# A change to a kernel

A Trainium2 kernel in raw Bass. Each change is traced through the code before it is run; then its result is given, and at the end why.

## The inputs

From the reference program:

~~~python
kernel_name = 'mk_dlrm_tower_d1_rec_r8_2d8ee4'
~~~

The reference program's inputs, by name, type and shape:

~~~text
dense_ctx: float32 [2048, 16]
ids: int32 [2048, 16]
tbl_0: float32 [12500, 16]
tbl_1: float32 [1250, 16]
tbl_2: float32 [1250, 16]
tbl_3: float32 [125000, 16]
tbl_4: float32 [1000, 16]
tbl_5: float32 [1250, 16]
tbl_6: float32 [12500, 16]
tbl_7: float32 [1000, 16]
tbl_8: float32 [12500, 16]
tbl_9: float32 [125000, 16]
tbl_10: float32 [1000, 16]
tbl_11: float32 [12500, 16]
tbl_12: float32 [1250, 16]
tbl_13: float32 [1000, 16]
tbl_14: float32 [125000, 16]
tbl_15: float32 [1000, 16]
r_x0: float32 [2048, 39, 16]
W_top1: float32 [272, 512]
b_top1: float32 [512]
W_top2: float32 [512, 256]
b_top2: float32 [256]
W_top3: float32 [256, 1]
L0_rec_w: float32 [16, 16, 16]
L0_rec_alpha: float32 [624, 16]
L0_rec_hv: float32 [16, 16, 1]
~~~

## The kernel

This version passes the check below. Parts that the changes do not touch are left out, as marked.

~~~python
from contextlib import ExitStack
import concourse.bass as bass
from concourse import mybir
B, F, S, D, K = 2048, 39, 16, 16, 16
P = 128
BT = 4
CH = BT * P
NCH = B // CH
# ... lines 9 to 14 stand in the diff
X_SLOTS = 5
VOCAB = [12500, 1250, 1250, 125000, 1000, 1250, 12500, 1000, 12500, 125000, 1000, 12500, 1250, 1000, 125000, 1000]
TP = 125
NEW = [[0, 1, 2, 3], [4, 5, 6], [7, 8, 9], [10, 11, 12, 13], [14, 15]]
HOT_FIRST = [[1], [4, 5], [7], [10, 12, 13], [15]]
HOT_LATER = [[1], [4, 5], [7], [10, 13], [15]]
HOT = sum(HOT_LATER, []) + [f for f in sum(HOT_FIRST, []) if f not in sum(HOT_LATER, [])]
N_LATER = len(sum(HOT_LATER, []))
N_HOT = len(HOT)
KT = {f: VOCAB[f] // TP for f in HOT}
KT_AT = {f: sum(KT[g] for g in HOT[:n]) for n, f in enumerate(HOT)}
KT_ALL = sum(KT.values())
H1, H2 = 512, 256
def _windows():
    found = []
    for ft in range(FT):
        fs = range(8 * ft, min(8 * ft + 8, F))
        found.append(next((base, inner) for base in range(S * D) for inner in range(4, 9)
                          if all(0 <= 256 * f // F - (base + 13 * (f % 8 // 2) + inner * (f % 2))
                                 and (256 * f + 255) // F - (base + 13 * (f % 8 // 2) + inner * (f % 2)) < CW
                                 for f in fs)))
    return found
WINDOWS = _windows()
# ... lines 38 to 52 stand in the diff
        for c, g in TABLES_0.get(slot, []):
            tables += [(c, f, slot) for f in (HOT_LATER if c else HOT_FIRST)[g]]
        wins += WINS_0.get(slot, [])
    return tables, wins
SEQ_TABLES, SEQ_WINS = _sequence()
def program(nc, t):
    fp32, bf16, fp16, i32 = mybir.dt.float32, mybir.dt.bfloat16, mybir.dt.float16, mybir.dt.int32
    ALU, ACT = mybir.AluOpType, mybir.ActivationFunctionType
    AX = mybir.AxisListType
    ctx = ExitStack()
    with ctx:
        def sb(name, shape, dt):
            return ctx.enter_context(nc.sbuf_tensor(name, shape, dt))
        def sem(name):
# ... lines 67 to 81 stand in the diff
        table = sb("table", [TP, KT_ALL, D], fp32)
        parts = sb("parts", [TP, KT_ALL, 3, D], bf16)
        ids_all = sb("ids_all", [P, B // P, S], i32)
# ... lines 85 to 124 stand in the diff
        gathered = [sem(f"gathered_{g}") for g in range(FT)]
        y_stored = sem("y_stored")
        ids_cast = sem("ids_cast")
        padded = sem("padded")
        v_made = sem("v_made")
        v_spread = sem("v_spread")
        alpha_split = sem("alpha_split")
        alpha_rest = sem("alpha_rest")
        ab_summed = sem("ab_summed")
        ab_kept = sem("ab_kept")
        ab_turned = sem("ab_turned")
# ... lines 136 to 141 stand in the diff
        gathers_begun = sem("gathers_begun")
        hot_made = sem("hot_made")
        hot_used = sem("hot_used")
        rows_kept = sem("rows_kept")
        e_spread = sem("e_spread")
        win_turned = sem("win_turned")
        win_kept = sem("win_kept")
        prod_made = sem("prod_made")
        z_summed = sem("z_summed")
        z_kept = sem("z_kept")
        h1_summed = sem("h1_summed")
        h1_made = sem("h1_made")
        h2_summed = sem("h2_summed")
# ... lines 155 to 161 stand in the diff
            return i * N_LATER + (len(SEQ_TABLES) - N_LATER + sum(HOT_LATER, []).index(f))
        def place_window(i, first, c, ft):
            if first:
                return SEQ_WINS.index((c, ft))
            return i * FT + (len(SEQ_WINS) - FT + ft)
        def hot_tables(i, first, slot):
            return [(c, f) for c, g in (TABLES_0 if first else TABLES_N).get(slot, [])
                    for f in (HOT_FIRST if c == 0 else HOT_LATER)[g]]
        def windows_of(first, slot):
            return (WINS_0 if first else WINS_N).get(slot, [])
# ... lines 172 to 174 left out
        def place_slot(first, c, f):
            return place_table(0, True, c, f) % 2 if first else sum(HOT_LATER, []).index(f) % 2
        def hot_free(i, first, c, f):
            if first:
                return place_table(0, True, c, f) - 1
            n = sum(HOT_LATER, []).index(f)
            return i * N_LATER + (len(SEQ_TABLES) - N_LATER + max(n - 1, 0))
        def group_of(f):
            return next(g for g in range(FT) if f in NEW[g])
        ab_bank = w_bank + o_bank
        turned_bank = [v_bank, z_bank[0], z_bank[1], w_bank[0], w_bank[1]]
        m_bank = [w_bank[2], w_bank[0], w_bank[1]]
        block = ctx.enter_context(nc.Block())
        @block.sync
# ... lines 189 to 220 stand in the diff
            with sp.Fori(0, NCH - 1) as i:
                for u in range(UNITS):
                    reload_x0(i, u)
            for u in range(UNITS - X_SLOTS):
                reload_x0(NCH - 1, u)
        @block.gpsimd
        def _(pool):
            def gathers(g, hot):
                for f in NEW[g]:
                    if f not in hot:
                        for bt in range(BT):
                            nc.gpsimd.indirect_dma_start(
                                out=e[:, bt, f * D:(f + 1) * D], out_offset=None, in_=t[f"tbl_{f}"][:, :],
                                in_offset=bass.IndirectOffsetOnAxis(ap=ids_now[:, bt, f:f + 1], axis=0)
# ... lines 235 to 237 left out
            def in_first(g):
                return 16 * BT * (len(NEW[g]) - len(HOT_FIRST[g]))
# ... lines 240 to 242 left out
            for g in range(FT):
                gathers(g, HOT_FIRST[g])
            def chunk_gathers(c, second):
                for g in range(FT):
                    fields = slice(NEW[g][0], NEW[g][-1] + 1)
                    pool.wait_ge(gathered[g], (c - 1) * per_chunk(g) + in_first(g))
                    pool.sem_inc(gathers_begun, 1)
                    nc.gpsimd.tensor_copy(ids_now[:, :, fields], ids_all[:, bass.ds(c * BT, BT), fields]).then_inc(ids_copied, 1)
# ... lines 251 to 256 left out
            with pool.Fori(2, NCH) as c:
                chunk_gathers(c, False)
        @block.vector
        def _(dve):
            def make_hot(i, first, c, f):
                at = place_table(i, first, c, f)
                slot = place_slot(first, c, f)
                if not first or at >= 2:
# ... lines 265 to 274 stand in the diff
                last.then_inc(hot_made, 1)
            def keep_rows(i, first, c, f):
                dve.wait_ge(hot_used, place_table(i, first, c, f) + 1)
                if not (first and c == 0):
                    dve.wait_ge(e_spread, spreads_that_read(i, first, group_of(f)))
                parts_ps = o_bank[place_slot(first, c, f)][:, 0:BT * 3 * D].rearrange("p (b s d) -> p b d s", b=BT, s=3)
                nc.vector.tensor_reduce(e[:, :, f * D:(f + 1) * D], parts_ps, AX.X, ALU.add).then_inc(rows_kept, 1)
            dve.wait_ge(in_ids_flat, 16)
            nc.vector.tensor_scalar(ids_half[:], ids_flat[:], 2048.0, None, ALU.min).then_inc(ids_cast, 1)
            nc.vector.memset(e[:, :, S * D:], 0.0).then_inc(padded, 1)
            dve.wait_ge(in_alpha, 16)
            for n in range(3):
                src = alpha[:] if n == 0 else alpha_r[:, n - 1, :, :]
                if n > 0:
                    dve.wait_ge(alpha_rest, n)
                nc.vector.tensor_copy(alpha_p[:, :, n, :], src).then_inc(alpha_split, 1)
                if n < 2:
                    dve.wait_ge(alpha_split, n + 1)
# ... lines 293 to 319 stand in the diff
                    pending.remove(item)
                    keep_rows(i, first, item[1], item[2])
            def make_tables(i, first, slot):
                for c, f in hot_tables(i, first, slot):
                    if first:
                        place = place_table(0, True, c, f)
                        keep_pending(i, first, lambda x: x[0] <= place - 2)
                    else:
# ... lines 328 to 354 stand in the diff
                if more:
                    keep_pending(i, first, lambda x: True)
            chunk_units(0, True, True)
            with dve.Fori(1, NCH - 1) as i:
                chunk_units(i, False, True)
# ... lines 360 to 386 stand in the diff
                begun = BT * (len(NEW[ft]) - len(HOT_FIRST[ft]))
                if not (first and c == 0):
                    begun = (i + 1) * (BT * (len(NEW[ft]) - len(HOT_LATER[ft]))) + begun
                act.wait_ge(gathered[ft], begun * 16)
                if first and c == 0:
                    act.wait_ge(padded, 1)
                else:
                    act.wait_ge(win_turned, place_window(0, True, 0, ft) + 1 if first
                                else (i - 1) * FT + (len(SEQ_WINS) - FT + ft) + 1)
                base, inner = WINDOWS[ft]
                for lo in range(2):
                    for bt in range(BT):
                        src = bass.AP(e, bt * EC + base + inner * lo, [[BT * EC, P], [13, 4], [0, 2], [1, CW]])
                        dst = bass.AP(e_cols, bt * FT * P + ft * P + 2 * CW * lo,
                                      [[BT * FT * P, P], [4 * CW, 4], [CW, 2], [1, CW]])
                        last = nc.scalar.copy(dst, src)
                last.then_inc(e_spread, 1)
# ... lines 404 to 458 stand in the diff
                        pe.wait_ge(rows_kept, hot_free(i, first, c, f))
                    half = place_slot(first, c, f)
                    for bt in range(BT):
                        for k in range(KT[f]):
                            last = nc.tensor.matmul(o_bank[half][:, bt * 3 * D:(bt + 1) * 3 * D],
                                                    onehot[:, half, k, bt * P:(bt + 1) * P],
                                                    parts[:, KT_AT[f] + k, :, :].rearrange("p s d -> p (s d)"),
                                                    start=k == 0, stop=k == KT[f] - 1)
                    last.then_inc(hot_used, 1)
            def turn_windows(i, first, slot):
                for c, ft in windows_of(first, slot):
                    at = place_window(i, first, c, ft)
                    pe.wait_ge(e_spread, at + 1)
# ... lines 472 to 478 stand in the diff
            for ft in range(FT):
                for d in range(D // 2):
                    last = nc.tensor.matmul(ab_bank[ft][:, d * 3 * K:(d + 1) * 3 * K], windows_c[:, ft, d, :],
                                            alpha_p[:, ft, :, :].rearrange("p s k -> p (s k)"), start=True, stop=True)
                last.then_inc(ab_summed, 1)
# ... lines 484 to 557 stand in the diff
    windows_c = np.zeros((P, FT, D // 2, 2, 8, CW), np.uint16)
    for f in range(F):
        for g in range(256):
            j, d = divmod(g, D)
            windows_c[(f % 8) * 16 + j, f // 8, d // 2, d % 2, f % 8, (256 * f + g) // F - window_start(f)] = 0x3F80
# ... lines 563 to 570 stand in the diff
    from concourse.bass_utils import run_bass_kernel_spmd
# ... lines 572 to 588 stand in the diff
    t = {name.removesuffix("_dram"): nc.dram_tensor(name, value.shape, mybir.dt.from_np(value.dtype), kind="ExternalInput").ap()
# ... lines 590 to 595 stand in the diff
~~~

## The check

Each version is built for the chip and then run in the instruction-level simulator with its race detector on. The run must end, and the outputs must be finite and agree with the reference within bounds. A version can fail by a data race, a semaphore race, a deadlock, NaN or inf, wrong values, a read of memory that it has not written, or a refusal by the build. The simulator fills memory that was never written with NaN and refuses most reads of bytes that still belong to an earlier tile. The race detector takes semaphore waits and drains, with what follows from them, as order. Queue order serves between TensorE's matmuls and transposes, except in the row-tile case below; on another engine it does not order a compute instruction's write after an earlier compute instruction's read, whatever the distance. It also counts as data races, when nothing orders them, two engines on one PSUM bank and 32-partition quadrant, reads included; two matmuls from different row tiles of one tiling mode into one bank and quadrant; and two Pool instructions in which different Q7 cores both read or both write the same 16 partitions, the cores being counted from each operand's start partition. A wait on an engine's compute instruction covers its earlier compute instructions. Most reads of SBUF or PSUM bytes last written under another tensor's name are refused, padding included.

## Change 1, to the kernel above

~~~diff
--- before.py
+++ after.py
@@ -9,6 +9,7 @@
 FT = (F + 7) // 8
 HP = D // 2
 QH = HP // 2
+HB = CH // 2
 UNITS = 2 * FT
 CW = 8
 ZW = 2 * K
@@ -38,15 +39,17 @@
 def window_start(f):
     base, inner = WINDOWS[f // 8]
     return base + 13 * (f % 8 // 2) + inner * (f % 2)
+AT_IDENT, AT_H_MASK, AT_K_MASK = 0, P, 3 * P
+N_CONSTS = 3 * P + K
 EC = max(window_start(f) for f in range(8 * FT)) + CW
-TABLES_0 = {-1: [(0, 0), (0, 1)], 0: [(0, 2)], 1: [(1, 0)], 2: [(0, 3)], 3: [(1, 1)], 4: [(0, 4)], 5: [(1, 2)],
+TABLES_0 = {-1: [(0, 0), (0, 1)], 0: [(0, 2)], 1: [(0, 3)], 2: [(0, 4)], 3: [(1, 0)], 4: [(1, 1)], 5: [(1, 2)],
             6: [(1, 3)], 7: [(1, 4)]}
-WINS_0 = {-1: [(0, 0)], 0: [(0, 1)], 2: [(0, 2)], 3: [(1, 0)], 4: [(0, 3)], 5: [(1, 1)], 6: [(0, 4)], 7: [(1, 2)],
+WINS_0 = {-1: [(0, 0)], 0: [(0, 1)], 1: [(0, 2)], 2: [(0, 3)], 3: [(0, 4)], 5: [(1, 0)], 6: [(1, 1)], 7: [(1, 2)],
           8: [(1, 3)], 9: [(1, 4)]}
-TABLES_N = {0: [(1, 0)], 2: [(1, 1)], 4: [(1, 2)], 5: [(1, 3)], 7: [(1, 4)]}
-WINS_N = {3: [(1, 0)], 5: [(1, 1)], 7: [(1, 2)], 8: [(1, 3)], 9: [(1, 4)]}
-TOWER_STEPS = [("layer1", m) for m in range(H1 // P)] + \
-              [("layer2", n, half) for n in range(H2 // P) for half in range(2)] + [("layer3",)]
+TABLES_N = {0: [(1, 0)], 2: [(1, 1)], 4: [(1, 2)], 6: [(1, 3)], 7: [(1, 4)]}
+WINS_N = {5: [(1, 0)], 6: [(1, 1)], 7: [(1, 2)], 8: [(1, 3)], 9: [(1, 4)]}
+TOWER_STEPS = [[("layer1", 0), ("layer1", 1)], [("layer1", 2), ("layer1", 3)], [("layer2", 0)], [("layer2", 1)],
+               [("layer3", 0)]]
 def _sequence():
     tables, wins = [], []
     for slot in range(-1, UNITS):
@@ -67,15 +70,15 @@
             return ctx.enter_context(nc.semaphore(name))
         banks = [ctx.enter_context(nc.psum_tensor(f"bank{n}", [P, 512], fp32)) for n in range(8)]
         z_bank, o_bank, v_bank, w_bank = banks[0:2], banks[2:4], banks[4], banks[5:8]
-        ident = sb("ident", [P, P], fp32)
-        h_mask = sb("h_mask", [P, 2 * P], fp32)
-        k_mask = sb("k_mask", [P, K], fp32)
+        consts = sb("consts", [P, N_CONSTS], fp32)
+        ident = consts[:, AT_IDENT:AT_IDENT + P]
+        h_mask = consts[:, AT_H_MASK:AT_H_MASK + 2 * P]
+        k_mask = consts[:, AT_K_MASK:AT_K_MASK + K]
         row_no = sb("row_no", [P, KT_ALL], fp32)
         alpha = sb("alpha", [P, FT, K], fp32)
         alpha_r = sb("alpha_r", [P, 2, FT, K], fp32)
         alpha_p = sb("alpha_p", [P, FT, 3, K], bf16)
-        w_dk = sb("w_dk", [P, 2, D], fp32)
-        hv_dk = sb("hv_dk", [P, 2], fp32)
+        w_hv = sb("w_hv", [P, 2, D + 1], fp32)
         v_dk = sb("v_dk", [P, 2, D], fp32)
         v_diag = sb("v_diag", [P, 2, 2 * P], fp32)
         m_w = sb("m_w", [P, FT, 2 * P], fp32)
@@ -85,40 +88,42 @@
         ids_now = sb("ids_now", [P, BT, S], i32)
         ids_flat = sb("ids_flat", [P, S * B // P], i32)
         ids_half = sb("ids_half", [P, S * B // P], fp16)
-        ids_b = sb("ids_b", [TP, N_LATER, B], fp16)
-        ids_b0 = sb("ids_b0", [TP, N_HOT - N_LATER, CH], fp16)
+        ids_b = sb("ids_b", [TP, N_LATER, B - CH], fp16)
+        ids_b0 = sb("ids_b0", [TP, N_HOT, CH], fp16)
         onehot = sb("onehot", [TP, 2, max(KT.values()), CH], bf16)
         e = sb("e", [P, BT, EC], fp32)
         e_cols = sb("e_cols", [P, BT, FT * P], fp32)
         e_win = sb("e_win", [P, FT, CH], fp32)
-        x0 = sb("x0", [P, X_SLOTS, QH * CH], fp32)
-        prod = sb("prod", [P, 2, QH * CH], fp32)
-        tower = sb("tower", [P, 8 * CH], fp32)
-        h1 = tower[:, 0:4 * CH].rearrange("p (a c) -> p a c", a=H1 // P)
-        h2 = tower[:, 4 * CH:6 * CH].rearrange("p (a c) -> p a c", a=H2 // P)
-        z_t = tower[:, 6 * CH:8 * CH].rearrange("p (a c) -> p a c", a=2)
+        x0 = sb("x0", [P, X_SLOTS, HP * HB], fp32)
+        prod = sb("prod", [P, 2, HP * HB], fp32)
+        tower = sb("tower", [P, FT * D // 4 * P + FT * P], fp32)
+        h1 = tower[:, 0:4 * HB].rearrange("p (a c) -> p a c", a=H1 // P)
+        h2 = tower[:, 4 * HB:6 * HB].rearrange("p (a c) -> p a c", a=H2 // P)
+        z_t = tower[:, 6 * HB:8 * HB].rearrange("p (a c) -> p a c", a=2)
         n_win = FT * D // 2 * P
         windows_c = tower[:, 0:n_win // 2].bitcast(bf16).rearrange("p (g d c) -> p g d c", g=FT, d=D // 2)
         ab = tower[:, n_win // 2:n_win // 2 + FT * P].rearrange("p (g c) -> p g c", g=FT)
+        rest_1 = sb("rest_1", [TP, 2, KT[HOT[0]], D], fp32)
         spare = x0[:, 3:5, :].rearrange("p a c -> p (a c)")
-        rest = [spare[0:TP, n * KT_ALL * D:(n + 1) * KT_ALL * D].rearrange("p (k d) -> p k d", d=D) for n in range(2)]
-        ab_t = spare[:, 2 * KT_ALL * D:2 * KT_ALL * D + FT * 2 * P].rearrange("p (g a c) -> p g a c", g=FT, a=2)
-        ctx_t = sb("ctx_t", [D, B], fp32)
+        n_rest = (KT_ALL - KT[HOT[0]]) * D
+        rest = [spare[0:TP, n * n_rest:(n + 1) * n_rest].rearrange("p (k d) -> p k d", d=D) for n in range(2)]
+        ab_t = spare[:, 2 * n_rest:2 * n_rest + FT * 2 * P].rearrange("p (g a c) -> p g a c", g=FT, a=2)
+        w1_ctx = sb("w1_ctx", [D, H1 + B], fp32)
         w1_z = sb("w1_z", [P, 2, H1], fp32)
-        w1_c = sb("w1_c", [D, H1], fp32)
         w2 = sb("w2", [P, H1 // P, H2], fp32)
-        w3 = sb("w3", [P, H2 // P], fp32)
-        b1 = sb("b1", [P, H1 // P], fp32)
-        b2 = sb("b2", [P, H2 // P], fp32)
-        y_row = sb("y_row", [1, CH], fp32)
+        b_w3 = sb("b_w3", [P, (H1 + 2 * H2) // P], fp32)
+        b1, b2, w3 = b_w3[:, 0:H1 // P], b_w3[:, H1 // P:(H1 + H2) // P], b_w3[:, (H1 + H2) // P:]
+        y_row = sb("y_row", [1, HB], fp32)
         in_ids = sem("in_ids")
         in_ids_flat = sem("in_ids_flat")
         ids_stored = sem("ids_stored")
-        in_ids_b = [sem(f"in_ids_b{n}") for n in range(N_HOT)]
+        in_ids_b0 = [sem(f"in_ids_b0_{n}") for n in range(2)]
+        in_ids_b = sem("in_ids_b")
         in_row_no = sem("in_row_no")
         in_small = sem("in_small")
         in_alpha = sem("in_alpha")
         in_win = sem("in_win")
+        in_table_1 = sem("in_table_1")
         in_tables = sem("in_tables")
         in_tower = sem("in_tower")
         in_x0 = [sem(f"in_x0_{slot}") for slot in range(X_SLOTS)]
@@ -136,6 +141,8 @@
         ab_t_kept = sem("ab_t_kept")
         m_summed = sem("m_summed")
         m_kept = sem("m_kept")
+        split_1 = sem("split_1")
+        rest_1_made = sem("rest_1_made")
         split = sem("split")
         rest_made = sem("rest_made")
         ids_copied = sem("ids_copied")
@@ -155,7 +162,8 @@
         h2_made = sem("h2_made")
         y_summed = sem("y_summed")
         y_kept = sem("y_kept")
-        N_SMALL_LOADS, N_TOWER_LOADS = 5, 7
+        N_SMALL_LOADS, N_TOWER_LOADS = 2, 4
+        HEAD = KT[HOT[0]]
         def place_table(i, first, c, f):
             if first:
                 return [s[:2] for s in SEQ_TABLES].index((c, f))
@@ -189,32 +197,29 @@
         def _(sp):
             def load_x0(unit, slot):
                 sp.dma_start(x0[:, slot, :], t["x0"][bass.ds(unit * 2 * CW, 2 * CW), :].unsqueeze(1).to_broadcast(
-                    [2 * CW, CW, QH * CH])).then_inc(in_x0[slot], 16)
+                    [2 * CW, CW, HP * HB])).then_inc(in_x0[slot], 16)
+            def ids_to_all(out, fields, rows):
+                return sp.dma_start(out, t["ids_half"][fields, rows].unsqueeze(0).to_broadcast(
+                    [TP, fields.stop - fields.start, rows.stop - rows.start]))
             sp.dma_start(ids_flat[:], t["ids_t"].rearrange("f (a b) -> (f a) b", b=S * B // P)).then_inc(in_ids_flat, 16)
+            sp.dma_start(windows_c, t["windows_c"].bitcast(bf16)).then_inc(in_win, 16)
             sp.dma_start(ids_all[:], t["ids"].rearrange("(t p) f -> p t f", p=P)).then_inc(in_ids, 16)
-            sp.dma_start(alpha[:], t["alpha"].rearrange("(g p) k -> p g k", p=P)).then_inc(in_alpha, 16)
-            sp.dma_start(windows_c, t["windows_c"].bitcast(bf16)).then_inc(in_win, 16)
             sp.wait_ge(ids_stored, 16)
-            for f in sum(HOT_FIRST, []):
-                n = HOT.index(f)
-                row = t["ids_half"][f:f + 1, :]
-                if n < N_LATER:
-                    sp.dma_start(ids_b[:, n, :], row.to_broadcast([TP, B])).then_inc(in_ids_b[n], 16)
-                else:
-                    sp.dma_start(ids_b0[:, n - N_LATER, :], row[:, 0:CH].to_broadcast([TP, CH])).then_inc(in_ids_b[n], 16)
-            for unit in range(3):
+            ids_to_all(ids_b0[:, 0:1, :], slice(0, 1), slice(0, CH)).then_inc(in_ids_b0[0], 16)
+            load_x0(0, 0)
+            ids_to_all(ids_b0[:, 1:, :], slice(1, N_HOT), slice(0, CH)).then_inc(in_ids_b0[1], 16)
+            for unit in range(1, 3):
                 load_x0(unit, unit)
-            sp.dma_start(w1_z[:], t["w1_z"].rearrange("(a p) n -> p a n", p=P)).then_inc(in_tower, 16)
-            sp.dma_start(w1_c[:], t["w1_c"]).then_inc(in_tower, 16)
-            sp.dma_start(ctx_t[:], t["ctx_t"]).then_inc(in_tower, 16)
-            sp.dma_start(b1[:], t["b1"]).then_inc(in_tower, 16)
+            ids_to_all(ids_b[:, :, 0:CH], slice(0, N_LATER), slice(CH, 2 * CH)).then_inc(in_ids_b, 16)
             sp.wait_ge(split, 3)
             sp.wait_ge(m_summed, (FT + 1) // 2)
             for unit in range(3, X_SLOTS):
                 load_x0(unit, unit)
+            sp.dma_start(w1_z[:], t["w1_z"].rearrange("(a p) n -> p a n", p=P)).then_inc(in_tower, 16)
+            sp.dma_start(w1_ctx[:], t["w1_ctx"]).then_inc(in_tower, 16)
+            sp.dma_start(b_w3[:], t["b_w3"]).then_inc(in_tower, 16)
             sp.dma_start(w2[:], t["w2"].rearrange("(a p) n -> p a n", p=P)).then_inc(in_tower, 16)
-            sp.dma_start(b2[:], t["b2"]).then_inc(in_tower, 16)
-            sp.dma_start(w3[:], t["w3"]).then_inc(in_tower, 16)
+            ids_to_all(ids_b[:, :, CH:], slice(0, N_LATER), slice(2 * CH, B)).then_inc(in_ids_b, 16)
             def reload_x0(i, u):
                 sp.wait_ge(prod_made, i * UNITS + u + 1)
                 load_x0(i * UNITS + u + X_SLOTS, u % X_SLOTS)
@@ -265,10 +270,11 @@
                     dve.wait_ge(hot_used, hot_free(i, first, c, f))
                 n = HOT.index(f)
                 if first and c == 0:
-                    dve.wait_ge(in_ids_b[n], 16)
-                    ids = ids_b[:, n, 0:CH] if n < N_LATER else ids_b0[:, n - N_LATER, :]
+                    dve.wait_ge(in_ids_b0[min(n, 1)], 16)
+                    ids = ids_b0[:, n, :]
                 else:
-                    ids = ids_b[:, n, bass.ds((i + 1) * CH, CH)]
+                    dve.wait_ge(in_ids_b, 16 if first else 32)
+                    ids = ids_b[:, n, bass.ds(i * CH, CH)]
                 for k in range(KT[f]):
                     last = nc.vector.tensor_scalar(onehot[:, slot, k, :], ids, row_no[0:TP, KT_AT[f] + k:KT_AT[f] + k + 1],
                                                    None, ALU.is_equal)
@@ -293,27 +299,36 @@
                     nc.vector.tensor_tensor(alpha_r[:, n, :, :], src, alpha_p[:, :, n, :], ALU.subtract).then_inc(alpha_rest, 1)
             dve.wait_ge(in_small, 16 * N_SMALL_LOADS)
             for a in range(2):
-                last = nc.vector.tensor_scalar(v_dk[:, a, :], w_dk[:, a, :], hv_dk[:, a:a + 1], None, ALU.mult)
+                last = nc.vector.tensor_scalar(v_dk[:, a, :], w_hv[:, a, 0:D], w_hv[:, a, D:D + 1], None, ALU.mult)
             last.then_inc(v_made, 1)
             dve.wait_ge(v_made, 1)
             for a in range(2):
                 last = nc.vector.tensor_tensor(
                     v_diag[:, a, :].rearrange("p (g k h) -> p g k h", g=HP, k=K),
                     v_dk[:, a, :].rearrange("p (g h) -> p g h", g=HP).unsqueeze(2).to_broadcast([P, HP, K, 2]),
-                    k_mask[:].unsqueeze(1).unsqueeze(3).to_broadcast([P, HP, K, 2]), ALU.mult)
+                    k_mask.unsqueeze(1).unsqueeze(3).to_broadcast([P, HP, K, 2]), ALU.mult)
             last.then_inc(v_spread, 1)
+            dve.wait_ge(in_table_1, 16)
+            for n in range(3):
+                src = table[:, 0:HEAD, :] if n == 0 else rest_1[:, n - 1, :, :]
+                if n > 0:
+                    dve.wait_ge(rest_1_made, n)
+                nc.vector.tensor_copy(parts[:, 0:HEAD, n, :], src).then_inc(split_1, 1)
+                if n < 2:
+                    dve.wait_ge(split_1, n + 1)
+                    nc.vector.tensor_tensor(rest_1[:, n, :, :], src, parts[:, 0:HEAD, n, :], ALU.subtract).then_inc(rest_1_made, 1)
             for ft in range(FT):
                 dve.wait_ge(ab_summed, ft + 1)
                 nc.vector.tensor_reduce(ab[:, ft, :].rearrange("p (d k) -> p d k", k=K),
                                         ab_bank[ft][:, 0:D // 2 * 3 * K].rearrange("p (d s k) -> p d k s", s=3, k=K),
                                         AX.X, ALU.add).then_inc(ab_kept, 1)
-            for n in range(2):
+            dve.wait_ge(in_row_no, 16)
+            def make_rest(n):
                 dve.wait_ge(split, n + 1)
                 if n == 1:
                     dve.wait_ge(rest_made, 1)
-                nc.vector.tensor_tensor(rest[n], table[:] if n == 0 else rest[0], parts[:, :, n, :],
+                nc.vector.tensor_tensor(rest[n], table[:, HEAD:, :] if n == 0 else rest[0], parts[:, HEAD:, n, :],
                                         ALU.subtract).then_inc(rest_made, 1)
-            dve.wait_ge(in_row_no, 16)
             pending = []
             def keep_pending(i, first, keep_if):
                 for item in [x for x in pending if keep_if(x)]:
@@ -328,27 +343,37 @@
                         place = sum(HOT_LATER, []).index(f)
                     make_hot(i, first, c, f)
                     pending.append((place, c, f, slot))
-            make_tables(0, True, -1)
-            for ft in range(0, FT, 2):
-                n = min(2, FT - ft)
-                dve.wait_ge(m_summed, ft // 2 + 1)
-                src = m_bank[ft // 2][:, 0:n * 2 * P].rearrange("p (a c) -> p a c", a=n)
-                nc.vector.tensor_tensor(m_w[:, ft:ft + n, :], src, h_mask[:].unsqueeze(1).to_broadcast([P, n, 2 * P]),
-                                        ALU.mult).then_inc(m_kept, 1)
-            keep_pending(0, True, lambda x: True)
+            def cut_m(n):
+                dve.wait_ge(m_summed, n + 1)
+                groups = min(2, FT - 2 * n)
+                nc.vector.tensor_tensor(m_w[:, 2 * n:2 * n + groups, :],
+                                        m_bank[n][:, 0:groups * 2 * P].rearrange("p (a c) -> p a c", a=groups),
+                                        h_mask.unsqueeze(1).to_broadcast([P, groups, 2 * P]), ALU.mult).then_inc(m_kept, 1)
+            make_rest(0)
+            head = hot_tables(0, True, -1)
+            make_hot(0, True, *head[0])
+            make_rest(1)
+            cut_m(0)
+            keep_rows(0, True, *head[0])
+            for c, f in head[1:]:
+                make_hot(0, True, c, f)
+                pending.append((place_table(0, True, c, f), c, f, -1))
+            cut_m(1)
+            cut_m(2)
             def chunk_units(i, first, more):
                 for u in range(UNITS):
-                    ft = u // 2
+                    ft = u % FT
                     dve.wait_ge(in_x0[u % X_SLOTS], i * 32 + 16 * (u // X_SLOTS + 1))
-                    if u % 2 == 0:
+                    if u < FT:
                         dve.wait_ge(win_kept, place_window(i, True, 0, ft) + 1 if first
                                     else (i - 1) * FT + (len(SEQ_WINS) - FT + ft) + 1)
                     if not first or u >= 2:
                         dve.wait_ge(z_summed, i * UNITS + u - 1)
                     nc.vector.tensor_tensor(
-                        prod[:, u % 2, :].rearrange("p (q b) -> p q b", q=QH),
-                        x0[:, u % X_SLOTS, :].rearrange("p (q b) -> p q b", q=QH),
-                        e_win[:, ft, :].unsqueeze(1).to_broadcast([P, QH, CH]), ALU.mult).then_inc(prod_made, 1)
+                        prod[:, u % 2, :].rearrange("p (q b) -> p q b", q=HP),
+                        x0[:, u % X_SLOTS, :].rearrange("p (q b) -> p q b", q=HP),
+                        e_win[:, ft, u // FT * HB:(u // FT + 1) * HB].unsqueeze(1).to_broadcast([P, HP, HB]),
+                        ALU.mult).then_inc(prod_made, 1)
                     if more:
                         make_tables(i, first, u)
                         keep_pending(i, first, lambda x: x[3] < u)
@@ -360,27 +385,27 @@
             chunk_units(NCH - 1, False, False)
         @block.scalar
         def _(act):
-            act.dma_start(row_no[:], t["row_no"]).then_inc(in_row_no, 16)
-            for f in HOT:
-                act.dma_start(table[:, KT_AT[f]:KT_AT[f] + KT[f], :],
-                              t[f"tbl_{f}"].rearrange("(p k) d -> p k d", p=TP)).then_inc(in_tables, 16)
+            act.dma_start(alpha[:], t["alpha"].rearrange("(g p) k -> p g k", p=P)).then_inc(in_alpha, 16)
             act.wait_ge(ids_cast, 1)
             act.dma_start(t["ids_half"].rearrange("f (a b) -> (f a) b", b=S * B // P), ids_half[:]).then_inc(ids_stored, 16)
-            act.dma_start(ident[:], t["ident"]).then_inc(in_small, 16)
-            act.dma_start(k_mask[:], t["k_mask"]).then_inc(in_small, 16)
-            act.dma_start(h_mask[:], t["h_mask"]).then_inc(in_small, 16)
-            act.dma_start(w_dk[:], t["w_dk"].rearrange("(a p) h -> p a h", p=P)).then_inc(in_small, 16)
-            act.dma_start(hv_dk[:], t["hv_dk"]).then_inc(in_small, 16)
-            act.wait_ge(in_tables, 16 * N_HOT)
-            nc.scalar.copy(parts[:, :, 0, :], table[:]).then_inc(split, 1)
-            for n in range(2):
-                act.wait_ge(rest_made, n + 1)
-                nc.scalar.copy(parts[:, :, n + 1, :], rest[n]).then_inc(split, 1)
+            act.dma_start(consts[:], t["consts"]).then_inc(in_small, 16)
+            act.dma_start(w_hv[:], t["w_hv"].rearrange("(a p) h -> p a h", p=P)).then_inc(in_small, 16)
+            def load_table(f):
+                return act.dma_start(table[:, KT_AT[f]:KT_AT[f] + KT[f], :], t[f"tbl_{f}"].rearrange("(p k) d -> p k d", p=TP))
+            load_table(HOT[0]).then_inc(in_table_1, 16)
+            act.dma_start(row_no[:], t["row_no"]).then_inc(in_row_no, 16)
+            for f in HOT[1:]:
+                load_table(f).then_inc(in_tables, 16)
+            act.wait_ge(in_tables, 16 * (N_HOT - 1))
+            nc.scalar.copy(parts[:, HEAD:, 0, :], table[:, HEAD:, :]).then_inc(split, 1)
             for ft in range(FT):
                 act.wait_ge(ab_turned, ft + 1)
                 src = turned_bank[ft][:, 0:2 * CW * CW].rearrange("p (m c) -> p m c", c=CW)
                 nc.scalar.copy(ab_t[:, ft, :, :].rearrange("p s (f h c) -> p (s f) h c", h=2, c=CW),
                                src.unsqueeze(2).to_broadcast([P, 2 * 8, 2, CW])).then_inc(ab_t_kept, 1)
+            for n in range(2):
+                act.wait_ge(rest_made, n + 1)
+                nc.scalar.copy(parts[:, HEAD:, n + 1, :], rest[n]).then_inc(split, 1)
             def spread_e(i, first, c, ft):
                 hot = (HOT_FIRST if first and c == 0 else HOT_LATER)[ft]
                 act.wait_ge(rows_kept, place_table(i, first, c, hot[-1]) + 1)
@@ -404,55 +429,52 @@
             def keep_windows(i, first, c, ft):
                 act.wait_ge(win_turned, place_window(i, first, c, ft) + 1)
                 if not (first and c == 0):
-                    act.wait_ge(prod_made, i * UNITS + 2 * ft + 2)
+                    act.wait_ge(prod_made, i * UNITS + FT + ft + 1)
                 nc.scalar.copy(e_win[:, ft, :], v_bank[:]).then_inc(win_kept, 1)
             spread_e(0, True, 0, 0)
             keep_windows(0, True, 0, 0)
-            act.wait_ge(in_tower, 16 * N_TOWER_LOADS)
-            def tower_step(i, step):
-                if step[0] == "layer1":
-                    m = step[1]
-                    act.wait_ge(h1_summed, i * (H1 // P) + m + 1)
-                    nc.scalar.activation(h1[:, m, :], w_bank[m % 3][:], ACT.Relu, bias=b1[:, m:m + 1]).then_inc(h1_made, 1)
-                elif step[0] == "layer2" and step[2] == 1:
-                    n = step[1]
-                    act.wait_ge(h2_summed, i * (H2 // P) + n + 1)
-                    nc.scalar.activation(h2[:, n, :], w_bank[n + 1][:], ACT.Relu, bias=b2[:, n:n + 1]).then_inc(h2_made, 1)
-                elif step[0] == "layer3":
-                    act.wait_ge(y_summed, i + 1)
-                    nc.scalar.copy(y_row[:], w_bank[0][0:1, :]).then_inc(y_kept, 1)
-                    act.wait_ge(y_kept, i + 1)
-                    act.dma_start(t["out"][bass.ds(i, 1), :], y_row[:]).then_inc(y_stored, 16)
+            def tower_step(n, step):
+                layer, m = step
+                if layer == "layer1":
+                    act.wait_ge(h1_summed, n * (H1 // P) + m + 1)
+                    nc.scalar.activation(h1[:, m, :], w_bank[m % 3][:, 0:HB], ACT.Relu, bias=b1[:, m:m + 1]).then_inc(h1_made, 1)
+                elif layer == "layer2":
+                    act.wait_ge(h2_summed, n * (H2 // P) + m + 1)
+                    nc.scalar.activation(h2[:, m, :], w_bank[m + 1][:, 0:HB], ACT.Relu, bias=b2[:, m:m + 1]).then_inc(h2_made, 1)
+                else:
+                    act.wait_ge(y_summed, n + 1)
+                    nc.scalar.copy(y_row[:], w_bank[0][0:1, 0:HB]).then_inc(y_kept, 1)
+                    act.wait_ge(y_kept, n + 1)
+                    act.dma_start(t["out"][bass.ds(n, 1), :], y_row[:]).then_inc(y_stored, 16)
             def chunk_rest(i, first, more):
-                def windows(slot, spread_only=False, keep_only=False):
+                def windows(slot):
                     for c, ft in (windows_of(first, slot) if more else []):
-                        if not keep_only:
-                            spread_e(i, first, c, ft)
-                        if not spread_only:
-                            keep_windows(i, first, c, ft)
-                def keep_z(half):
-                    act.wait_ge(z_summed, i * UNITS + UNITS - 1 + half)
-                    nc.scalar.copy(z_t[:, half, :], z_bank[half][:]).then_inc(z_kept, 1)
+                        spread_e(i, first, c, ft)
+                        keep_windows(i, first, c, ft)
                 for u in range(UNITS):
-                    windows(u, spread_only=u == UNITS - 1)
-                    if not first and u < len(TOWER_STEPS):
-                        tower_step(i - 1, TOWER_STEPS[u])
-                keep_z(0)
-                keep_z(1)
-                windows(UNITS - 1, keep_only=True)
-                if not first:
-                    act.wait_ge(y_stored, i * 16)
+                    windows(u)
+                    half, step = divmod(u, FT)
+                    now = 2 * i + half
+                    if u >= FT or not first:
+                        if step == FT - 1 and not (first and half == 1):
+                            act.wait_ge(y_stored, (now - 1) * 16)
+                        for piece in TOWER_STEPS[step]:
+                            tower_step(now - 1, piece)
+                    if step == FT - 1:
+                        act.wait_ge(z_summed, i * UNITS + u + 1)
+                        nc.scalar.copy(z_t[:].rearrange("p a c -> p (a c)"), z_bank[half][:]).then_inc(z_kept, 1)
             chunk_rest(0, True, True)
             with act.Fori(1, NCH - 1) as i:
                 chunk_rest(i, False, True)
             chunk_rest(NCH - 1, False, False)
-            for step in TOWER_STEPS:
-                tower_step(NCH - 1, step)
-            act.wait_ge(y_stored, 16 * NCH)
+            act.wait_ge(y_stored, 16 * (2 * NCH - 1))
+            for piece in sum(TOWER_STEPS, []):
+                tower_step(2 * NCH - 1, piece)
+            act.wait_ge(y_stored, 16 * 2 * NCH)
         @block.tensor
         def _(pe):
-            def table_rows(i, first, slot):
-                for c, f in hot_tables(i, first, slot):
+            def table_rows(i, tables, first):
+                for c, f in tables:
                     at = place_table(i, first, c, f)
                     pe.wait_ge(hot_made, at + 1)
                     if not first or at >= 2:
@@ -472,7 +494,7 @@
                     if not first or at >= 1:
                         pe.wait_ge(win_kept, at)
                     for bt in range(BT):
-                        last = nc.tensor.transpose(v_bank[:, bt * P:(bt + 1) * P], e_cols[:, bt, ft * P:(ft + 1) * P], ident[:])
+                        last = nc.tensor.transpose(v_bank[:, bt * P:(bt + 1) * P], e_cols[:, bt, ft * P:(ft + 1) * P], ident)
                     last.then_inc(win_turned, 1)
             pe.wait_ge(alpha_split, 3)
             pe.wait_ge(in_win, 16)
@@ -484,74 +506,83 @@
             pe.wait_ge(in_small, 16 * N_SMALL_LOADS)
             for ft in range(FT):
                 pe.wait_ge(ab_kept, ft + 1)
-                nc.tensor.transpose(turned_bank[ft][:, 0:P], ab[:, ft, :], ident[:]).then_inc(ab_turned, 1)
+                nc.tensor.transpose(turned_bank[ft][:, 0:P], ab[:, ft, :], ident).then_inc(ab_turned, 1)
             pe.wait_ge(v_spread, 1)
-            for ft in range(FT):
-                pe.wait_ge(ab_t_kept, min(ft + 2, FT))
-                at = ft % 2 * 2 * P
-                for a in range(2):
-                    last = nc.tensor.matmul(m_bank[ft // 2][:, at:at + 2 * P], ab_t[:, ft, a, :], v_diag[:, a, :],
-                                            start=a == 0, stop=a == 1)
-                if ft % 2 or ft == FT - 1:
-                    last.then_inc(m_summed, 1)
+            def sum_m(n):
+                for ft in range(2 * n, min(2 * n + 2, FT)):
+                    pe.wait_ge(ab_t_kept, min(ft + 2, FT))
+                    at = ft % 2 * 2 * P
+                    for a in range(2):
+                        last = nc.tensor.matmul(m_bank[n][:, at:at + 2 * P], ab_t[:, ft, a, :], v_diag[:, a, :],
+                                                start=a == 0, stop=a == 1)
+                last.then_inc(m_summed, 1)
+            sum_m(0)
+            pe.wait_ge(split_1, 3)
+            head = hot_tables(0, True, -1)
+            table_rows(0, head[:1], True)
+            turn_windows(0, True, -1)
+            sum_m(1)
+            sum_m(2)
             pe.wait_ge(split, 3)
-            table_rows(0, True, -1)
-            turn_windows(0, True, -1)
+            table_rows(0, head[1:], True)
             pe.wait_ge(m_kept, (FT + 1) // 2)
             def contract(i, u):
-                ft, half = divmod(u, 2)
+                half, ft = divmod(u, FT)
                 pe.wait_ge(prod_made, i * UNITS + u + 1)
-                for q in range(QH):
-                    at = (QH * half + q) * ZW
-                    last = nc.tensor.matmul(z_bank[half][q * ZW:(q + 1) * ZW, :], m_w[:, ft, at:at + ZW],
-                                            prod[:, u % 2, q * CH:(q + 1) * CH], start=ft == 0, stop=ft == FT - 1)
+                for hp in range(HP):
+                    a, q = divmod(hp, QH)
+                    last = nc.tensor.matmul(z_bank[half][q * ZW:(q + 1) * ZW, a * HB:(a + 1) * HB],
+                                            m_w[:, ft, hp * ZW:(hp + 1) * ZW], prod[:, u % 2, hp * HB:(hp + 1) * HB],
+                                            start=ft == 0 and a == 0, stop=ft == FT - 1)
                 last.then_inc(z_summed, 1)
-            def tower_step(i, step):
-                if step[0] == "layer1":
-                    m = step[1]
+            def tower_step(n, step):
+                layer, m = step
+                if layer == "layer1":
                     if m == 0:
-                        pe.wait_ge(z_kept, i * 2 + 2)
+                        pe.wait_ge(z_kept, n + 1)
                     if m == 3:
-                        pe.wait_ge(h1_made, i * (H1 // P) + 1)
+                        pe.wait_ge(h1_made, n * (H1 // P) + 1)
+                    out = w_bank[m % 3][:, 0:HB]
                     for k in range(2):
-                        nc.tensor.matmul(w_bank[m % 3][:], w1_z[:, k, m * P:(m + 1) * P], z_t[:, k, :],
-                                         start=k == 0, stop=False)
-                    nc.tensor.matmul(w_bank[m % 3][:], w1_c[:, m * P:(m + 1) * P], ctx_t[:, bass.ds(i * CH, CH)],
+                        nc.tensor.matmul(out, w1_z[:, k, m * P:(m + 1) * P], z_t[:, k, :], start=k == 0, stop=False)
+                    nc.tensor.matmul(out, w1_ctx[:, m * P:(m + 1) * P], w1_ctx[:, bass.ds(H1 + n * HB, HB)],
                                      start=False, stop=True).then_inc(h1_summed, 1)
-                elif step[0] == "layer2":
-                    _, n, half = step
-                    for m in range(2 * half, 2 * half + 2):
-                        if n == 0:
-                            pe.wait_ge(h1_made, i * (H1 // P) + max(m, 2) + 1)
-                        last = nc.tensor.matmul(w_bank[n + 1][:], w2[:, m, n * P:(n + 1) * P], h1[:, m, :],
-                                                start=m == 0, stop=m == H1 // P - 1)
-                    if half == 1:
-                        last.then_inc(h2_summed, 1)
+                elif layer == "layer2":
+                    for k in range(H1 // P):
+                        if m == 0:
+                            pe.wait_ge(h1_made, n * (H1 // P) + max(k, 2) + 1)
+                        last = nc.tensor.matmul(w_bank[m + 1][:, 0:HB], w2[:, k, m * P:(m + 1) * P], h1[:, k, :],
+                                                start=k == 0, stop=k == H1 // P - 1)
+                    last.then_inc(h2_summed, 1)
                 else:
-                    for n in range(H2 // P):
-                        pe.wait_ge(h2_made, i * (H2 // P) + n + 1)
-                        last = nc.tensor.matmul(w_bank[0][0:1, :], w3[:, n:n + 1], h2[:, n, :], start=n == 0, stop=n == 1)
+                    for k in range(H2 // P):
+                        pe.wait_ge(h2_made, n * (H2 // P) + k + 1)
+                        last = nc.tensor.matmul(w_bank[0][0:1, 0:HB], w3[:, k:k + 1], h2[:, k, :],
+                                                start=k == 0, stop=k == H2 // P - 1)
                     last.then_inc(y_summed, 1)
             def chunk_all(i, first, more):
                 for u in range(UNITS):
-                    if not first and u < 2:
-                        pe.wait_ge(z_kept, (i - 1) * 2 + u + 1)
+                    half, step = divmod(u, FT)
+                    if not first and step == 0:
+                        pe.wait_ge(z_kept, 2 * i + half - 1)
                     contract(i, u)
                     if more:
                         if first:
                             turn_windows(i, first, u)
-                        table_rows(i, first, u)
+                        table_rows(i, hot_tables(i, first, u), first)
                         if not first:
                             turn_windows(i, first, u)
-                    if not first and u < len(TOWER_STEPS):
-                        tower_step(i - 1, TOWER_STEPS[u])
+                    if u >= FT or not first:
+                        if first and u == FT:
+                            pe.wait_ge(in_tower, 16 * N_TOWER_LOADS)
+                        for piece in TOWER_STEPS[step]:
+                            tower_step(2 * i + half - 1, piece)
             chunk_all(0, True, True)
-            pe.wait_ge(in_tower, 16 * N_TOWER_LOADS)
             with pe.Fori(1, NCH - 1) as i:
                 chunk_all(i, False, True)
             chunk_all(NCH - 1, False, False)
-            for step in TOWER_STEPS:
-                tower_step(NCH - 1, step)
+            for piece in sum(TOWER_STEPS, []):
+                tower_step(2 * NCH - 1, piece)
 def _constants():
     import numpy as np
     part = np.arange(P)
@@ -563,8 +594,8 @@
     h_mask = ((part[:, None] // CW) % 2 == np.arange(2 * P)[None, :] % 2).astype(np.float32)
     k_mask = (part[:, None] % K == np.arange(K)[None, :]).astype(np.float32)
     row_no = np.concatenate([part[:, None] * KT[f] + np.arange(KT[f])[None, :] for f in HOT], axis=1).astype(np.float32)
-    return {"windows_c": windows_c.reshape(P, FT, D // 2, P), "h_mask": h_mask, "k_mask": k_mask,
-            "row_no": row_no, "ident": np.eye(P, dtype=np.float32)}
+    return {"windows_c": windows_c.reshape(P, FT, D // 2, P), "row_no": row_no,
+            "consts": np.concatenate([np.eye(P, dtype=np.float32), h_mask, k_mask], axis=1)}
 def kernel(**inputs):
     import numpy as np
     import concourse.bacc as bacc
@@ -572,17 +603,19 @@
     a = {name: np.asarray(value) for name, value in inputs.items()}
     w1 = a["W_top1"]
     x0 = np.concatenate([a["r_x0"], np.zeros((B, 8 * FT - F, D), np.float32)], axis=1)
-    x0 = x0.reshape(NCH, CH, FT, 8, 2, QH, 2).transpose(0, 2, 4, 3, 6, 5, 1)
+    x0 = x0.reshape(2 * NCH, HB, FT, 8, HP, 2).transpose(0, 2, 3, 5, 4, 1)
     arrays = _constants()
     arrays.update({f"tbl_{f}": a[f"tbl_{f}"] for f in range(S)})
     arrays.update({
-        "ids": a["ids"], "ids_t": a["ids"].T, "x0": x0.reshape(NCH * UNITS * 2 * CW, QH * CH), "ctx_t": a["dense_ctx"].T,
+        "ids": a["ids"], "ids_t": a["ids"].T[HOT + [f for f in range(S) if f not in HOT]],
+        "x0": x0.reshape(NCH * UNITS * 2 * CW, HP * HB),
         "alpha": np.concatenate([a["L0_rec_alpha"], np.zeros((P * FT - S * F, K), np.float32)]),
-        "w_dk": a["L0_rec_w"].transpose(2, 0, 1).reshape(D // 2, 2, K, D).transpose(1, 0, 2, 3).reshape(D * K, D),
-        "hv_dk": a["L0_rec_hv"].transpose(1, 0, 2).reshape(D // 2, 2, K).transpose(1, 0, 2).reshape(2, P).T,
-        "w1_z": w1[0:K * D].reshape(K, HP, 2, H1).transpose(1, 0, 2, 3).reshape(K * D, H1), "w1_c": w1[K * D:],
-        "b1": a["b_top1"].reshape(H1 // P, P).T, "w2": a["W_top2"], "b2": a["b_top2"].reshape(H2 // P, P).T,
-        "w3": a["W_top3"].reshape(H2 // P, P).T,
+        "w_hv": np.concatenate([a["L0_rec_w"].transpose(2, 0, 1), a["L0_rec_hv"].transpose(1, 0, 2)], axis=2)
+                .reshape(D // 2, 2, K, D + 1).transpose(1, 0, 2, 3).reshape(D * K, D + 1),
+        "w1_z": w1[0:K * D].reshape(K, HP, 2, H1).transpose(1, 0, 2, 3).reshape(K * D, H1),
+        "w1_ctx": np.concatenate([w1[K * D:], a["dense_ctx"].T], axis=1), "w2": a["W_top2"],
+        "b_w3": np.concatenate([a["b_top1"].reshape(H1 // P, P), a["b_top2"].reshape(H2 // P, P),
+                                a["W_top3"].reshape(H2 // P, P)]).T,
     })
     arrays = {f"{name}_dram": np.ascontiguousarray(value) for name, value in arrays.items()}
     nc = bacc.Bacc("TRN2", target_bir_lowering=False, num_devices=1)
@@ -590,6 +623,6 @@
          for name, value in arrays.items()}
     t["ids_half"] = nc.dram_tensor("ids_half_dram", (S, B), mybir.dt.float16).ap()
     out = nc.dram_tensor("out_dram", (B, 1), mybir.dt.float32, kind="ExternalOutput").ap()
-    t["out"] = out.rearrange("(c b) o -> c (b o)", c=NCH)
+    t["out"] = out.rearrange("(c b) o -> c (b o)", c=2 * NCH)
     program(nc, t)
     return run_bass_kernel_spmd(nc, [arrays], core_ids=[0]).results[0]["out_dram"]
~~~

### Trace

**Step 1. Hunks in order.**
- Constants: `HB = 256`, offsets into `consts`, new `TABLES_*`, `WINS_*` and grouped `TOWER_STEPS`.
- Buffers: `consts`, `w_hv`, `w1_ctx` and `b_w3` merge smaller ones. `ids_b` is now [125, 7, 1536], `ids_b0` [125, 8, 512]; `tower` shrinks; `rest_1` is new.
- Semaphores: `in_ids_b0` (two), one `in_ids_b`, `in_table_1`, `split_1`, `rest_1_made`.
- SP: broadcast id loads through `ids_to_all`; tower loads come later.
- Vector: id waits, head table split, `make_rest`, `cut_m`, units ordered by half.
- Scalar: load order, late `rest` copies, tower once per half chunk, `z_t` per half.
- Tensor: `sum_m`, early head rows, `contract` into column halves, tower per half.
- Host: layouts of x0, ids_t, w_hv, w1_ctx, b_w3 and out.

**Step 2. Space and aliases.** The SBUF total is near 191 KB per partition, well below 208 KiB. `KT` over `HOT` is 10, 8, 10, 8, 8, 8, 8, 10 = 70, so `n_rest` = 60·16 = 960. `spare` has 4096 floats; the rests take 0..1919 and `ab_t` 1920..3199. SP reloads slots 3 and 4 after `split` 3 and `m_summed` 3, past the last readers of both. In `tower`, 3200 floats hold `windows_c` (2560) and `ab` (640), and `z_t` ends at 2048. Scalar's first `z_t` write follows `z_summed` 5, after every PE read of `windows_c`.

**Step 3. Does `contract` lose partial sums?** The order is hp 0..3 (a = 0, quadrants 0..3), then hp 4..7 (a = 1). At ft = 0, `start=ft == 0 and a == 0` clears each quadrant's bits across the bank. The a = 1 matmuls find clear bits and overwrite columns 256..511; later ft accumulate both halves. The Trainium skill's PSUM page gives this as a valid idiom when columns are disjoint. By the written bits alone, values stay right.

**Step 4. Setup banks and cycles.** `m_bank` is banks 7, 5, 6; `turned_bank` is 4, 0, 1, 5, 6. `sum_m(0)` writes bank 7, whose `ab` reader ended by `ab_kept` 5. Head rows use bank 2, also kept. `turn_windows` writes bank 4 after `ab_t_kept` 3. `sum_m(1)` begins with `ab_t_kept` 4, which frees bank 5, and `sum_m(2)` waits for 5, which frees bank 6.

Could the interleaving stall? Vector makes hot 1, then needs `split` 2, which needs only `ab_turned` and `rest_made` 1. It keeps row 1 on `hot_used` 1; Scalar then spreads, PE turns and reaches `sum_m(1)`. Vector meanwhile makes fields 4 and 5 with `hot_used` 1. No cycle appears.

**Step 5. First chunk.** Table places are 1:0, 4:1, 5:2, 7:3, 10:4, 12:5, 13:6, 15:7, then chunk 1's seven at 8..14. At u = 1, making place 5 first keeps place 3, so window (0,2) gets `rows_kept` 4 and PE reaches place 4. At u = 2, place 6 is kept, giving 7 for window (0,3). At u = 3, place 7 is kept, giving 8 for (0,4). Chunk 1's windows at slots 5..9 need `rows_kept` 9, 11, 12, 14 and 15, kept by u = 4, 5, 6, 7 and 8. `keep_windows` waits `prod_made` FT + ft + 1, i.e. 6..10, the last reader of each `e_win[ft]`. The body of `spreads_that_read` is left out; all chunk 0 spreads are issued by slot 3.

**Step 6. Middle and last trips.** For i = 1, u = 0, `hot_free` is 15, so slot 0 of `onehot` is free. Windows 5..9 find rows kept earlier. PE waits `z_kept` 1 before u = 0 and 2 before u = 5. Tower n waits `z_kept` n + 1, issued after tower n - 1's `y_kept`, so bank 5 is free. `y_row` is rewritten after `y_stored` (now - 1)·16; the tail waits 112 for n = 7. These close.

**Step 7. Host layouts.** x0 rows run (half chunk, ft, f, parity), columns (hp, b); the unit index 10i + 5·half + ft matches. `ids_t` rows follow `HOT`, matching slices 0:1, 1:8 and 0:7; the gathers use unpermuted `ids_all`. `b_w3` columns are 4 + 2 + 2. Chunk 1 reads `ids_b` at i·CH = 0, loaded from rows 512..1023. Indices agree.

**Step 8. Can `in_ids_b` reach 16 without the first load?** Previously each field had its own semaphore and one load. Now SP issues `ids_to_all(ids_b[:, :, 0:CH], ...).then_inc(in_ids_b, 16)` and later `ids_to_all(ids_b[:, :, CH:], ...).then_inc(in_ids_b, 16)`. Vector runs `dve.wait_ge(in_ids_b, 16 if first else 32)`.

Between the two loads SP waits only `split` 3 and `m_summed` 3. Both come from the table and alpha chains; neither includes a wait on `in_ids_b`. SP never waits for the first load.

Does Vector's wait come before the second issue? Its first such wait is at u = 3, making place 8. Nothing holds SP's second load until then: `w2` and the tower loads carry no wait on Vector's units. Both loads can be in flight when the value 16 is tested.

The value 16 can therefore come from load 1, from load 2, or from a mixture. The Trainium skill's DMA page says completion is not FIFO per issuing engine, and that two in-flight DMAs on one semaphore can pass a threshold early. Same-queue issue closes nothing. Vector would then read `ids_b[:, n, 0:512]` possibly unlanded. The wait for 32 in the loop is sound, being the full total.

**Step 9. Other shared semaphores.** `in_tables` is awaited only at 16·7, `in_small` at 32 and `in_tower` at 64, all full totals. `in_x0[slot]` is reloaded after `prod_made`, which follows the earlier wait. `in_ids_b0` and `in_table_1` are separate per awaited load. Only `in_ids_b` is awaited at a partial total with unordered increments.

**Step 10. Weighing.** Arithmetic, setup banks and progress hold. The fault found is the wait for 16 on `in_ids_b`, which two unordered increments can meet. It follows from issue structure rather than from timing, and it concerns the semaphore before the dependent reads of `ids_b`. The forecast is a semaphore race, with a small chance that the check treats one queue's loads as ordered.

Verdict before the run: it fails with a semaphore race (chance of passing: 22 in 100).

### Result

The version failed with a semaphore race.

~~~text
SemaphoreRace: DVE (I-851) waits for semaphore $105 in_ids_b >= 16, which can be met by SP (I-61) (incremented it to 16) and also by SP (I-70) (incremented it to 32): on hardware the wait may pass after either.
~~~

## Why change 1 failed

Another version passed the same check. Against the failing version (the hunks that bear on the fault; 4 others are left out):

~~~diff
--- before.py
+++ after.py
@@ -118,7 +118,7 @@
         in_ids_flat = sem("in_ids_flat")
         ids_stored = sem("ids_stored")
         in_ids_b0 = [sem(f"in_ids_b0_{n}") for n in range(2)]
-        in_ids_b = sem("in_ids_b")
+        in_ids_b = [sem(f"in_ids_b_{n}") for n in range(2)]
         in_row_no = sem("in_row_no")
         in_small = sem("in_small")
         in_alpha = sem("in_alpha")
@@ -210,7 +210,7 @@
             ids_to_all(ids_b0[:, 1:, :], slice(1, N_HOT), slice(0, CH)).then_inc(in_ids_b0[1], 16)
             for unit in range(1, 3):
                 load_x0(unit, unit)
-            ids_to_all(ids_b[:, :, 0:CH], slice(0, N_LATER), slice(CH, 2 * CH)).then_inc(in_ids_b, 16)
+            ids_to_all(ids_b[:, :, 0:CH], slice(0, N_LATER), slice(CH, 2 * CH)).then_inc(in_ids_b[0], 16)
             sp.wait_ge(split, 3)
             sp.wait_ge(m_summed, (FT + 1) // 2)
             for unit in range(3, X_SLOTS):
@@ -219,7 +219,7 @@
             sp.dma_start(w1_ctx[:], t["w1_ctx"]).then_inc(in_tower, 16)
             sp.dma_start(b_w3[:], t["b_w3"]).then_inc(in_tower, 16)
             sp.dma_start(w2[:], t["w2"].rearrange("(a p) n -> p a n", p=P)).then_inc(in_tower, 16)
-            ids_to_all(ids_b[:, :, CH:], slice(0, N_LATER), slice(2 * CH, B)).then_inc(in_ids_b, 16)
+            ids_to_all(ids_b[:, :, CH:], slice(0, N_LATER), slice(2 * CH, B)).then_inc(in_ids_b[1], 16)
             def reload_x0(i, u):
                 sp.wait_ge(prod_made, i * UNITS + u + 1)
                 load_x0(i * UNITS + u + X_SLOTS, u % X_SLOTS)
@@ -273,7 +273,7 @@
                     dve.wait_ge(in_ids_b0[min(n, 1)], 16)
                     ids = ids_b0[:, n, :]
                 else:
-                    dve.wait_ge(in_ids_b, 16 if first else 32)
+                    dve.wait_ge(in_ids_b[0 if first else 1], 16)
                     ids = ids_b[:, n, bass.ds(i * CH, CH)]
                 for k in range(KT[f]):
                     last = nc.vector.tensor_scalar(onehot[:, slot, k, :], ids, row_no[0:TP, KT_AT[f] + k:KT_AT[f] + k + 1],
~~~

Two SP loads increment one semaphore: `ids_to_all(ids_b[:, :, 0:CH], ...).then_inc(in_ids_b, 16)` and, later, `ids_to_all(ids_b[:, :, CH:], ...).then_inc(in_ids_b, 16)`. Between them SP waits only for `split` 3 and `m_summed` 3, neither of which depends on the first load having landed. Vector's first use, place 8 at u = 3, runs `dve.wait_ge(in_ids_b, 16 if first else 32)`. Both loads may be in flight by then, so either increment can satisfy the 16: SP (I-61) brings it to 16, SP (I-70) to 32. That is the message's pair. The wait for 32 is sound, being the full total.

The rule comes from the message and from the Trainium skill's DMA page: completion is not FIFO per issuing engine, and two in-flight DMAs on one semaphore can pass a threshold before the first has landed. A chip could therefore be harmed: Vector would compare stale bytes of `ids_b[:, n, 0:512]`. By that page's rule for k, a 125-partition load likely uses 5 engines, so each load would add 11 at once and two would give 22. Not run.

The repair's list of two semaphores, the two changed `then_inc` and `dve.wait_ge(in_ids_b[0 if first else 1], 16)` give each awaited load its own full total. This cures the fault.

The trace in hindsight. Step 8 decided it: it named both increments, the two SP waits between them, and Vector's wait for 16 at place 8. Step 8 holds on recount.

The message settles step 10's doubt: the increments of these two loads, though from one queue, are not taken as ordered. Four hunks of the passing version are not printed, so its pass cannot be read here as confirming the space finding of step 2, which rests on the recount, or the two column halves in one bank of step 3: the PSUM page, their only ground, speaks of the chip's `has_written` bits. Step 5 left the body of `spreads_that_read` open, as it said. No second fault was named.

To carry over. When loads that had a semaphore each are merged onto one, check every wait below the full total: unless a later load is issued only after that wait has passed, or only after the loads that the wait counts have landed, its increments can meet it, even from the same queue.
